# A change to a kernel

A Trainium2 kernel in raw Bass. Each change is traced through the code before it is run; then its result is given, and at the end why.

## The inputs

From the reference program:

~~~python
kernel_name = 'mk_gnn_preln_d2_gnn_r8_20d13c'
~~~

The reference program's inputs, by name, type and shape:

~~~text
x: float32 [1250, 512]
src: int32 [20000]
dst: int32 [20000]
L0_gnn_norm1_g: float32 [512]
L0_gnn_norm1_b: float32 [512]
L0_gnn_norm2_g: float32 [512]
L0_gnn_norm2_b: float32 [512]
L0_gnn_W_conv: float32 [512, 512]
L0_gnn_b_conv: float32 [512]
L0_gnn_Wq: float32 [512, 512]
L0_gnn_Wk: float32 [512, 512]
L0_gnn_Wv: float32 [512, 512]
L0_gnn_Wo: float32 [512, 512]
L0_gnn_proj: float32 [256, 64]
L1_gnn_eps: float32 []
L1_gnn_W1: float32 [512, 1024]
L1_gnn_b1: float32 [1024]
L1_gnn_g1: float32 [1024]
L1_gnn_be1: float32 [1024]
L1_gnn_W2: float32 [1024, 512]
L1_gnn_b2: float32 [512]
L1_gnn_g2: float32 [512]
L1_gnn_be2: float32 [512]
~~~

## The kernel

This version passes the check below. Parts that the changes do not touch are left out, as marked.

~~~python
from contextlib import ExitStack
import concourse.bass as bass
from concourse import mybir
F32 = mybir.dt.float32
F32R = mybir.dt.float32r
F16 = mybir.dt.float16
F8 = mybir.dt.float8e4
I32 = mybir.dt.int32
U8 = mybir.dt.uint8
ALU = mybir.AluOpType
ACT = mybir.ActivationFunctionType
AX = mybir.AxisListType
P = 128
KIB = 1024
N, D, HID, E = 1250, 512, 1024, 20000
HEADS, DH, M, MAXN = 8, 64, 256, 256
LN_EPS = BN_EPS = 1e-5
KEPS = 1e-6
T = 10
L = N // T
FB = D // P
HB = HID // P
EROW = E // L
GRAN = 32
GPR = EROW // GRAN
REACH = 8
WIDE = (GPR - 1 + REACH) * GRAN
W = 50
NW = N // W
LANE = 10
LANES = N // LANE
LPW = W // LANE
CPL = T * LANE
CODES = LPW * CPL
CHUNKS = REACH * GRAN // P
JOBS = LPW * CHUNKS
FAR = 2
PAD_DST = 2000
TILE_BASE = 1500
COLS = [(0, 450), (450, 400), (850, 400)]
NC = len(COLS)
Y_TILES = [(0, 1), (1, 2), (2, 4), (4, 6), (6, 8), (8, 10)]
Y_PIECES = [(a * L, b * L) for a, b in Y_TILES]
Y_OF = [next(j for j, (a, b) in enumerate(Y_TILES) if a <= i < b) for i in range(T)]
TILE_SHIFT, TILE_MUL = 17, 1049
# ... lines 46 to 48 left out
PARAMS = [("n1g", FB), ("n1b", FB), ("n2g", FB), ("n2b", FB), ("bc", FB),
          ("b1", HB), ("g1", HB), ("be1", HB), ("b2", FB), ("g2", FB), ("be2", FB)]
NPAR = sum(n for _, n in PARAMS)
# ... lines 52 to 54 left out
SLOTS = [s.split() for s in (
# ... lines 56 to 59 left out
SQ_AT, SPLIT_AT, H_AT = 4, 7, 7
SPARE = {"start": 18, "chosen": 7, "hT0": 3, "hT1": 2, "hT2": 3}
ROWS_AFTER = {0: (4,), 1: (5, 6), 2: (7,), 3: (8, 9)}
LONE_FROM = 8
COUNT_BANK = [t % 2 if t < LONE_FROM else 0 for t in range(NW)]
COUNT_PREV = [max((u for u in range(t) if COUNT_BANK[u] == COUNT_BANK[t]), default=None) for t in range(NW)]
LAST_IN_1 = max(t for t in range(NW) if COUNT_BANK[t])
assert len(SLOTS) == NW + 1
LAST = "A31 F2 D2 A02 A12 A22 A32 A33".split()
LAST_COLS = {"A32": (850, 300), "A33": (1150, 100)}
def unit_cols(name):
    return LAST_COLS.get(name, COLS[min(int(name[2]), NC - 1)])
A1_FIRST = [(f, c) for f in (0, 1) for c in range(NC)]
A1_REST = [(f, c) for c in range(NC) for f in (2, 3)]
FIRST_TILES = 2
PAIR_BANKS = {f"UK{g}": (2, 3) for g in range(4)} | {f"{u}{g}": (4, 5) for g in range(4) for u in ("UQ", "QT")}
LONE_BANKS = {name: bank for bank, names in enumerate((
# ... lines 77 to 80 left out
LAST_BANKS = (6, 4, 0, 1, 2, 3, 7, 5)
# ... lines 82 to 84 left out
    def take(name, bank):
        place[name] = (bank, used[bank])
        used[bank] += 1
# ... lines 88 to 97 left out
    for name, bank in zip(LAST, LAST_BANKS):
# ... lines 99 to 121 left out
    for j, bank in enumerate(END_BANKS):
# ... lines 123 to 125 left out
RAW = [name for slot in SLOTS for name in slot if name[0] == "A"]
OUT_TILES = [(0, 4), (4, 8), (8, 10)]
END_TILES = [(0, 2), (2, 4), (4, 6), (6, 8), (8, 10)]
END_ORDER, END_BANKS, END_DVE = (1, 0, 3, 2, 4), (7, 0, 1, 2, 6), (1, 3)
def out_tiles(f):
    return END_TILES if f == FB - 1 else OUT_TILES
def out_order(f):
    return END_ORDER if f == FB - 1 else range(len(OUT_TILES))
PLACE = plan_banks()
class Own:
    def __init__(self, eng, sem):
        self.eng, self.sem, self.n = eng, sem, 0
    def mark(self, ins):
        self.n += 1
        ins.then_inc(self.sem, 1)
        return self.n
    def after(self, n):
        self.eng.wait_ge(self.sem, n)
    def step(self, ins):
        self.after(self.mark(ins))
def gnn_kernel(nc, x, src, dst, params, eps, w_conv, wq, wk, wv, wo, proj, w1, w2, out):
    with ExitStack() as ctx:
        sems = {}
        def sem(name):
            if name not in sems:
                sems[name] = ctx.enter_context(nc.semaphore(name))
            return sems[name]
        def place(name, shape, dt, kib):
            pad = nc.sbuf_tensor(name + "_at", [P, int(kib * KIB)], U8)
            pad.__enter__()
            it = nc.sbuf_tensor(name, shape, dt)
            t = it.__enter__()
            it.__exit__(None, None, None)
            pad.__exit__(None, None, None)
            return t
# ... lines 161 to 167 left out
        ident = place("ident", [P, P], F32, 4.5)
# ... lines 169 to 190 left out
        st_row = place("st_row", [L, 2, 6], F32, 7.46875)
# ... lines 192 to 194 left out
        mv_row = place("mv_row", [L, T, 2], F32, 86.90625)
# ... lines 196 to 200 left out
        ln_s = place("ln_s", [L, T], F32, 87.25)
        ln_b = place("ln_b", [L, T], F32, 87.3125)
# ... lines 203 to 209 left out
        AT = place("AT", [L, T, N], F16, 8)
# ... lines 211 to 214 left out
        hT = place("hT", [P, FB, N], F32, 65)
        ring = place("ring", [P, 2, JOBS, CPL], F16, 112.75)
        S = place("S", [P, 2, JOBS, P], F16, 116.75)
# ... lines 218 to 236 left out
        HR = T
        hring = place("hring", [L, HR, D], F32, 182.25)
        x_in = [place(f"x_in{n}", [L, 2, D], F32, at) for n, at in enumerate((45, 49, 53, 57, 61))]
        def x_tile(i):
            return x_in[i // 2][:, i % 2, :]
# ... lines 242 to 261 left out
        x1 = place("x1", [L, T, D], F32, 154)
# ... lines 263 to 274 left out
        hring1 = place("hring1", [L, 3, D], F32, 146)
        first_rows = place("first_rows", [L, 2, D // 2], F32, 152)
# ... lines 277 to 281 left out
        banks = [ctx.enter_context(nc.psum_tensor(f"bank{i}", [P, 512], F32)) for i in range(8)]
        full = [sem(f"full{i}") for i in range(8)]
        free = [sem(f"free{i}") for i in range(8)]
        def open_group(eng, name):
            bank, turn = PLACE[name]
            if turn:
                eng.wait_ge(free[bank], turn)
            return banks[bank]
        def close_group(ins, name):
            ins.then_inc(full[PLACE[name][0]], 1)
        def read_group(eng, name):
            bank, turn = PLACE[name]
            eng.wait_ge(full[bank], turn + 1)
            return banks[bank]
        def free_group(ins, name):
            ins.then_inc(free[PLACE[name][0]], 1)
        def counts_of(t):
            return banks[COUNT_BANK[t]][0:L, 0:CODES].rearrange("p (d a) -> p a d", a=T)
        def at_of(A, t):
            return A[:, :, t * W:(t + 1) * W]
        def heads_of(name):
            g = int(name[2])
            return 2 * g, 2 * g + 1
        def pcol(name, k=0, n=1):
            return par[:, PAR0[name] + k:PAR0[name] + k + n]
        x_t = x.rearrange("(t l) d -> t l d", l=L)
        out_t = out.rearrange("(t l) d -> l t d", l=L)
        def load_edges(eng, a, row0, rows, width):
            e = (dst, src)[a]
            eng.dma_start(edge[row0:row0 + rows, a, 0:width],
                          bass.AP(e.tensor, e.offset + row0 * EROW, [[EROW, rows], [1, width]]))\
               .then_inc(sem(("d_dst", "d_src")[a]), 16)
        EDGE_LOADS = ((0, 112, WIDE), (112, L - 114, WIDE), (L - 2, 1, 2 * EROW), (L - 1, 1, EROW))
        def w_t(w):
            return w.rearrange("(k p) n -> p k n", p=P)
        ROWS = (slice(0, 112), slice(112, L))
        def load_x(eng, pair):
            i = 2 * pair
            for r in ROWS:
                eng.dma_start(x_in[pair][r], x_t[i:i + 2].rearrange("t l d -> l t d")[r])\
                   .then_inc(sem(f"d_x{pair}"), 16)
        def load_tile(eng, i):
            for r in ROWS:
                eng.dma_start(x_in[i // 2][r, i % 2, :], x_t[i][r]).then_inc(sem(f"d_x_{i}"), 16)
        def x_landed(eng, i):
            eng.wait_ge(sem(f"d_x_{i}" if i in (2, 3) else f"d_x{i // 2}"), 32)
        def store(eng, f, j, r):
            t0, t1 = out_tiles(f)[j]
            eng.dma_start(out_t[r, t0:t1, f * P:(f + 1) * P], x1[r, t0:t1, f * P:(f + 1) * P])\
               .then_inc(sem("d_out"), 16)
        NCONST = 10
# ... lines 333 to 377 left out
        def _(pool):
            own = Own(pool, sem("own_pool"))
            pool.memset(ones16[:], 1.0).then_inc(sem("s_ones"), 1)
            pool.iota(lane_from[:], [[LANE, LANES]], base=0, channel_multiplier=0,
                      allow_small_or_imprecise_dtypes=True).then_inc(sem("s_from"), 1)
            pool.iota(lane_base[:], [[-LANE, LANES], [0, CHUNKS]], base=-TILE_BASE // T, channel_multiplier=0,
                      allow_small_or_imprecise_dtypes=True).then_inc(sem("s_base"), 1)
            pool.memset(src_base[:], float(TILE_BASE)).then_inc(sem("s_base"), 1)
            pool.memset(tile_len[:], float(L)).then_inc(sem("s_base"), 1)
# ... lines 387 to 390 left out
            pool.iota(granule[:], [[1, GPR]], base=0, channel_multiplier=GPR,
                      allow_small_or_imprecise_dtypes=True).then_inc(c, 1)
            pool.iota(iota_code[:], [[1, CODES]], base=0, channel_multiplier=0,
                      allow_small_or_imprecise_dtypes=True).then_inc(c, 1)
            pool.memset(minus_half[:], -0.5).then_inc(c, 1)
            pool.memset(ones32[:], 1.0).then_inc(c, 1)
# ... lines 397 to 405 left out
            def row_scales(i, n, done):
                s, b = ln_s[:, i:i + n], ln_b[:, i:i + n]
                own.step(pool.tensor_tensor(s, ln_tmp[:, 0, i:i + n], minus_half[0:L, 0:n], ALU.pow))
                pool.tensor_tensor(b, ln_tmp[:, 1, i:i + n], s, ALU.mult).then_inc(done, 1)
            def inverse_root(k, done):
                pool.tensor_tensor(bn_tmp[:, 1, k:k + 1], var_eps[:, k:k + 1], minus_half[:, 0:1], ALU.pow).then_inc(done, 1)
            def batch_scales(k, n, g, b, done):
                s, t = bn_s[:, k:k + n], bn_t[:, k:k + n]
                own.step(pool.tensor_tensor(bn_tmp[:, 1, k:k + n], var_eps[:, k:k + n], minus_half[:, 0:n], ALU.pow))
                own.step(pool.tensor_tensor(s, bn_tmp[:, 1, k:k + n], g, ALU.mult))
                own.step(pool.tensor_tensor(bn_tmp[:, 0, k:k + n], mv_f[:, k:k + n, 0], s, ALU.mult))
                pool.tensor_tensor(t, b, bn_tmp[:, 0, k:k + n], ALU.subtract).then_inc(done, 1)
# ... lines 418 to 429 left out
            def normed(i):
                if i == 2:
                    pool.wait_ge(full[PLACE["G0"][0]], PLACE["G0"][1] + 1)
                if i >= 3:
                    pool.wait_ge(sem("s_hns"), i - 2)
                s, b = (bn_s, bn_t) if i else (bn_0[:, 0, :], bn_0[:, 1, :])
                pool.wait_ge(free[PLACE[f"hT{i}"][0]], PLACE[f"hT{i}"][1] + 1)
                for f in range(FB):
                    ins = pool.tensor_scalar(hn[:, i % 2, f, :], hT[:, f, i * L:(i + 1) * L], s[:, f:f + 1], b[:, f:f + 1],
                                             ALU.mult, ALU.add)
                ins.then_inc(sem("s_hn"), 1)
            pool.wait_ge(sem("s_bn0"), 2)
            for i in range(T):
                normed(i)
            for layer in range(2):
                pool.wait_ge(sem(f"s_mean_w{layer}"), 1)
                m, s = mean_w[layer], scale_w[layer]
                own.step(pool.tensor_scalar(m[:, 1:2], m[:, 0:1], 1e-30, None, ALU.add))
                pool.tensor_tensor(s[:, 0:1], m[:, 1:2], minus_half[:, 0:1], ALU.pow).then_inc(sem(f"s_scale_w{layer}"), 1)
            for f in range(FB - 1):
                pool.wait_ge(sem("s_mv2"), f + 1)
                batch_scales(f, 1, pcol("n2g", f), pcol("n2b", f), sem("s_bn2"))
            pool.wait_ge(sem("s_mv2"), FB)
            inverse_root(FB - 1, sem("s_root2"))
            def add_rows(i):
                pool.wait_ge(sem("s_hb"), i + 1)
                pool.wait_ge(sem("s_hhb"), i + 1)
                pool.tensor_tensor(x1[:, i, :], x1[:, i, :], hring1[:, i % 3, :], ALU.add).then_inc(sem("s_x1h"), 1)
            for i in range(T):
                pool.wait_ge(sem("s_mvb"), i + 1)
                row_scales(i, 1, sem("s_rsb"))
                if i >= 2:
                    add_rows(i - 2)
            add_rows(T - 2)
            add_rows(T - 1)
            n = 0
            def low_agg1(order):
                nonlocal n
                for f, ci in order:
                    c0, w = COLS[ci]
                    pool.wait_ge(sem("s_agh1"), n + 1)
                    pool.tensor_tensor(agg_lo[:, f, c0:c0 + w], aggf[:, n % 4, 0:w],
                                       agg_hi[:, f, c0:c0 + w], ALU.subtract)\
                        .then_inc(sem("s_agl1"), 1)
                    n += 1
            low_agg1(A1_FIRST)
            low_agg1(A1_REST)
            def low_z(b):
                pool.wait_ge(sem("s_ah"), b + 1)
                pool.tensor_tensor(a_lo[:, b, :], zr[:, b % 2, :], a_hi[:, b, :], ALU.subtract)\
                    .then_inc(sem("s_al"), 1)
            for b in range(HB):
                pool.wait_ge(sem("s_mvz"), b + 1)
                batch_scales(b, 1, pcol("g1", b), pcol("be1", b), sem("s_bnz"))
# ... lines 484 to 491 left out
        def _(act):
# ... lines 493 to 495 left out
            for a, name in enumerate(("d_dst", "d_src")):
                act.wait_ge(sem(name), 16 * len(EDGE_LOADS))
                act.activation(edge16[:, a, :], edge[:, a, :], ACT.Copy).then_inc(sem("s_edge16"), 1)
            def copy(o, i, scale=1.0):
                return act.activation(o, i, ACT.Copy, scale=scale)
            def rows_T(i):
                ps = read_group(act, f"hT{i}")
                free_group(copy(hT[:, :, i * L:(i + 1) * L],
                                ps[:, 0:FB * L].rearrange("p (f l) -> p f l", f=FB)), f"hT{i}")
            def rows(i):
                x_landed(act, i)
                act.wait_ge(sem("s_rs"), i + 1)
                act.activation(hring[:, i % HR, :], x_tile(i), ACT.Relu,
                               bias=ln_b[:, i:i + 1], scale=ln_s[:, i:i + 1]).then_inc(sem("s_h"), 1)
            SCALE = float(DH) ** -0.25
            def attention(name):
# ... lines 512 to 525 left out
                elif name in ("Q0", "Q1", "K0", "K1"):
                    a, f = "QK".index(name[0]), 2 * int(name[1])
                    ps = read_group(act, name)[:].rearrange("p (f n) -> p f n", f=2)
                    copy(tqk[:, a, f:f + 2, :], ps, SCALE).then_inc(sem("s_tqk"), 1)
                    free_group(act.activation(sq[:, a, f:f + 2, :], ps, ACT.Square, scale=SCALE), name)
                elif name[:2] == "MX":
# ... lines 532 to 579 left out
            def conv_weights():
                act.wait_ge(sem("d_wC"), 16)
                act.activation(sqr[:], wC[:], ACT.Square, accum_out=ssq[:]).then_inc(sem("s_ssq"), 1)
            def conv_weights_high():
                act.wait_ge(sem("s_wscale"), 1)
                act.activation(wC_hi[:], wC[:], ACT.Identity, scale=wscale[:, 0:1]).then_inc(sem("s_wch"), 1)
            def weight_squares(layer, half):
                raw_w, junk = ((w1_s, sq1), (w2_s, sq2))[layer]
                act.wait_ge(sem(f"d_w{layer + 1}{half}"), 16)
                if half:
                    act.wait_ge(sem(f"s_ssq_w{layer}"), half)
                act.activation(junk[:], raw_w[half][:], ACT.Square, accum_out=ssq_w[layer][:, half:half + 1])\
                   .then_inc(sem(f"s_ssq_w{layer}"), 1)
            def weight_mean(layer):
                name = f"F{layer + 1}"
                ps = read_group(act, name)
                copy(mean_w[layer][:, 0:1], ps[:, 0:1], 1.0 / (D * HID)).then_inc(sem(f"s_mean_w{layer}"), 1)
                act.wait_ge(sem(f"s_mean_w{layer}"), 1)
                act.sem_inc(free[PLACE[name][0]], 1)
            def weight_high(layer, half):
                act.wait_ge(sem(f"s_scale_w{layer}"), 1)
                hi, raw_w = ((w1_hi[:, 2 * half:2 * half + 2, :], w1_s), (w2_hi[:, 4 * half:4 * half + 4, :], w2_s))[layer]
                act.activation(hi, raw_w[half][:], ACT.Identity, scale=scale_w[layer][:, 0:1])\
                   .then_inc(sem(f"s_w{layer + 1}h"), 1)
            def conv_high(i):
                ps = read_group(act, f"G{i}")
                copy(hh[:, i, :], ps[0:L, :]).then_inc(sem("s_gh"), 1)
            rows(0)
            rows(1)
# ... lines 609 to 614 left out
            def counts_out(name):
                c = int(name[-1])
                c0, w = COLS[c]
                ps = read_group(act, name)
                if name[0] == "D":
                    free_group(copy(rdb[:, c0:c0 + w], ps[:, 0:w]), name)
                else:
                    n = RAW.index(name)
                    if n >= 2:
                        act.wait_ge(sem("s_raw"), n - 1)
                    free_group(copy(raw[:, n % 2, 0:w], ps[:, 0:w]), name)
            def late(name):
                return name[:2] in ("UQ", "MX")
            for t in range(len(SLOTS)):
                for name in [n for n in SLOTS[t] if not late(n)] if t else ():
                    if name == "FR":
                        ps = read_group(act, name)
                        copy(wcol[:, 0:1], ps[:, 0:1], 1.0 / D).then_inc(sem("s_fr"), 1)
                        act.wait_ge(sem("s_fr"), 1)
                        act.sem_inc(free[PLACE[name][0]], 1)
# ... lines 635 to 646 left out
                if t < NW:
                    act.wait_ge(sem("s_win"), t + 1)
                    copy(at_of(AT, t), counts_of(t)).then_inc(sem("s_at"), 1)
                if "FR" in SLOTS[t]:
                    conv_weights_high()
# ... lines 652 to 667 left out
            for f in range(FB):
                act.wait_ge(sem("s_bn2"), f + 1)
                for y0, y1 in ([(0, N)], [(0, N)], [(0, L), (L, N)], Y_PIECES[1:])[f]:
                    y = hT[:, f, y0:y1]
                    act.activation(y, y, ACT.Identity, bias=bn_t[:, f:f + 1], scale=bn_s[:, f:f + 1])\
                       .then_inc(sem("s_yna"), 1)
            def rows_T1(i):
                ps = read_group(act, f"g{i}")
                if i == 0:
                    act.wait_ge(sem("s_agg_terms"), 1)
                free_group(act.activation(hT[:, :, i * L:(i + 1) * L],
                                          ps[:, 0:FB * L].rearrange("p (f l) -> p f l", f=FB),
                                          ACT.Identity, scale=agg_terms[:, 3:4]), f"g{i}")
            ps = read_group(act, "x0")
            act.wait_ge(sem("s_x0_stats"), 1)
            copy(x1[:, 0, :], ps[0:L, :]).then_inc(sem("s_x0"), 1)
            act.wait_ge(sem("s_x0"), 1)
            act.sem_inc(free[PLACE["x0"][0]], 1)
            for i in range(T):
                act.wait_ge(sem("s_rsb"), i + 1)
                if i >= 3:
                    act.wait_ge(sem("s_x1h"), i - 2)
                    act.wait_ge(sem("s_hlb"), i - 2)
                    act.wait_ge(full[7], PLACE[f"g{i - 3}"][1] + 1)
                def normed_rows(o, columns, done):
                    act.activation(o[:, columns], x1[:, i, columns], ACT.Relu,
                                   bias=ln_b[:, i:i + 1], scale=ln_s[:, i:i + 1]).then_inc(sem(done), 1)
                if i < FIRST_TILES:
                    normed_rows(hh[:, i, :], slice(0, D // 2), "s_hh_first")
                    normed_rows(hh[:, i, :], slice(D // 2, D), "s_hhb")
                    normed_rows(hring1[:, i % 3, :], slice(0, D), "s_hb")
                else:
                    normed_rows(hring1[:, i % 3, :], slice(0, D), "s_hb")
                    normed_rows(hh[:, i, :], slice(0, D), "s_hhb")
                if i:
                    rows_T1(i - 1)
            rows_T1(T - 1)
            n = 0
            def high_agg1(order):
                nonlocal n
                for f, ci in order:
                    c0, w = COLS[ci]
                    act.wait_ge(sem("s_agf1"), n + 1)
                    copy(agg_hi[:, f, c0:c0 + w], aggf[:, n % 4, 0:w]).then_inc(sem("s_agh1"), 1)
                    n += 1
            high_agg1(A1_FIRST)
            high_agg1(A1_REST)
            def z_out(b, ci):
                c0, w = COLS[ci]
                if ci == 0 and b >= 2:
                    act.wait_ge(sem("s_al"), b - 1)
                ps = read_group(act, f"Z{b}{ci}")
                if b == ci == 0:
                    act.wait_ge(sem("s_undo"), 1)
                ins = act.activation(zr[:, b % 2, c0:c0 + w], ps[:, 0:w], ACT.Identity, bias=pcol("b1", b),
                                     scale=undo_w[0][:, 0:1])
                free_group(ins, f"Z{b}{ci}")
            def z_norm(b):
                act.wait_ge(sem("s_bnz"), b + 1)
                for c0, w in [(0, N)] if b < HB - 1 else COLS:
                    z = zr[:, b % 2, c0:c0 + w]
                    act.activation(z, z, ACT.Relu, bias=bn_t[:, b:b + 1], scale=bn_s[:, b:b + 1])\
                       .then_inc(sem("s_a"), 1)
# ... lines 731 to 737 left out
            def u_out(f, ci):
                c0, w = COLS[ci]
                ps = read_group(act, f"U{f}{ci}")
                if f == FB - 1:
                    act.wait_ge(sem("s_end_stats"), ci + 1)
                ins = act.activation(ur[:, f % 2, c0:c0 + w], ps[:, 0:w], ACT.Identity, bias=pcol("b2", f),
                                     scale=undo_w[1][:, 0:1])
                free_group(ins, f"U{f}{ci}")
            def u_norm(f):
# ... lines 747 to 749 left out
                if f == FB - 1:
                    for ci in range(NC):
                        bank, turn = PLACE[f"U{f}{ci}"]
                        act.wait_ge(free[bank], turn + 1)
                for j, (t0, t1) in enumerate(out_tiles(f)):
                    if f == FB - 1 and j in END_DVE:
# ... lines 756 to 770 left out
        def _(dve):
            own = Own(dve, sem("own_dve"))
# ... lines 773 to 779 left out
            dve.tensor_tensor(first[:, :, 0:LANES], below[:, 0:GPR, :], below[:, 1:, :], ALU.subtract)\
               .then_inc(sem("s_first"), 1)
            def row_terms(i):
                dve.tensor_scalar(ln_tmp[:, 0, i:i + 1], mv_row[:, i, 1:2], LN_EPS, None, ALU.add)
                return dve.tensor_scalar(ln_tmp[:, 1, i:i + 1], mv_row[:, i, 0:1], -1.0, None, ALU.mult)
            def row_stats(i):
                x_landed(dve, i)
                own.step(dve.bn_stats(st_row[:, i % 2, :], x_tile(i)))
                own.step(dve.bn_aggr(mv_row[:, i, :], st_row[:, i % 2, :]))
                row_terms(i).then_inc(sem("s_mv"), 1)
            for i in range(3):
                row_stats(i)
            own.step(dve.tensor_tensor(fall[:], edge[:, 0, 0:EROW], edge[:, 0, 1:EROW + 1], ALU.is_gt))
            dve.tensor_reduce(falls[:], fall[:], AX.X, ALU.max).then_inc(sem("s_falls"), 1)
            def twice(a):
                return a.unsqueeze(2).broadcast_to([P, CHUNKS * LANES, 2])
# ... lines 796 to 800 left out
            for a in range(2):
                dve.wait_ge(free[PLACE[f"chosen{a}"][0]], PLACE[f"chosen{a}"][1] + 1)
            def irregular_flag():
                ps = read_group(dve, "firsts")
                own.mark(dve.memset(from_row[:, LANES:], float(EROW * L // GRAN - 1)))
                own.mark(dve.tensor_copy(from_row[:, 0:LANES], ps[0:1, 0:LANES]))
                own.step(dve.tensor_copy(n_falls[:], ps[0:1, P:P + 1]))
                dve.sem_inc(free[PLACE["firsts"][0]], 1)
                own.step(dve.tensor_tensor(span_row[:], from_row[:, 1:], from_row[:, 0:LANES], ALU.subtract))
                own.step(dve.tensor_reduce(longest[:, 0:1], span_row[:], AX.X, ALU.max))
                own.step(dve.tensor_scalar(longest[:, 1:2], longest[:, 0:1], float(REACH - 1), None, ALU.is_gt))
                own.step(dve.tensor_tensor(irregular[:], longest[:, 1:2], n_falls[:], ALU.add))
                dve.sem_inc(sem("s_flag"), 1)
            def pairs(a):
                return a.rearrange("p (q d) -> p q d", d=2)
            def one_hots(t):
                if t >= 2:
                    dve.wait_ge(sem("s_win"), t - 1)
                jobs = slice(t * JOBS, (t + 1) * JOBS)
                for o, n, values in ((S, P, lane2), (ring, CPL, code2)):
                    shape = [P, JOBS, n // 2, 2]
                    ins = dve.tensor_tensor(o[:, t % 2].rearrange("p j (q d) -> p j q d", d=2),
                                            pairs(iota_code[:, 0:n]).unsqueeze(1).broadcast_to(shape),
                                            values[:, jobs, :].unsqueeze(2).broadcast_to(shape), ALU.is_equal)
                ins.then_inc(sem("s_hot"), 1)
            n_raw = [0]
            def attention(name):
                if name == "P":
                    ps = read_group(dve, name)
                    free_group(dve.tensor_copy(diag[:], ps[:, 0:32].rearrange("p (a n h) -> p a h n", a=2, n=2)), name)
                    dve.wait_ge(free[PLACE[name][0]], PLACE[name][1] + 1)
                elif name[:2] == "UK":
                    for j, h in enumerate(heads_of(name)):
# ... lines 834 to 863 left out
                elif name[0] == "D":
# ... lines 865 to 869 left out
                    else:
                        dve.wait_ge(free[PLACE[name][0]], PLACE[name][1] + 1)
                        ps = d
                    own.step(dve.tensor_scalar(d, ps, 1.0, wscale[:, 0:1], ALU.max, ALU.mult))
# ... lines 874 to 888 left out
            def weight_low(layer, half):
                dve.wait_ge(sem(f"s_w{layer + 1}h"), half + 1)
                lo, hi, raw_w = ((w1_lo, w1_hi, w1_s), (w2_lo, w2_hi, w2_s))[layer]
                k = raw_w[half].shape[1]
                ks = slice(k * half, k * half + k)
                dve.scalar_tensor_tensor(lo[:, ks, :], raw_w[half][:], scale_w[layer][:, 0:1], hi[:, ks, :],
                                         ALU.mult, ALU.subtract).then_inc(sem(f"s_w{layer + 1}l"), 1)
            def aggregate_terms():
                bound, inv, one_eps, scaled = (agg_terms[:, k:k + 1] for k in range(4))
                dve.wait_ge(sem("d_par"), 64)
                own.step(dve.tensor_scalar(one_eps, eps_col[:], 1.0, None, ALU.add))
                own.step(dve.scalar_tensor_tensor(bound, one_eps, -1.0, one_eps, ALU.mult, ALU.max))
                own.step(dve.tensor_scalar(bound, bound, 1.0, 32.0, ALU.max, ALU.mult))
                own.step(dve.reciprocal(inv, bound))
                own.step(dve.tensor_tensor(scaled, one_eps, inv, ALU.mult))
                dve.sem_inc(sem("s_agg_terms"), 1)
            def undo_terms():
                for layer in range(2):
                    dve.wait_ge(sem(f"s_scale_w{layer}"), 1)
                    own.mark(dve.reciprocal(undo_w[layer][:, 0:1], scale_w[layer][:, 0:1]))
                own.after(own.n)
                own.mark(dve.tensor_tensor(undo_w[0][:, 0:1], undo_w[0][:, 0:1], agg_terms[:, 0:1], ALU.mult))
                own.step(dve.tensor_tensor(undo_w[1][:, 1:2], undo_w[1][:, 0:1], undo_w[1][:, 0:1], ALU.mult))
                dve.sem_inc(sem("s_undo"), 1)
            def feature_stats(f, ci, ap):
                return dve.bn_stats(st_f[:, f, ci, :], ap)
            def tile_stats(i):
                dve.wait_ge(free[PLACE[f"hT{i}"][0]], PLACE[f"hT{i}"][1] + 1)
                for f in range(FB):
                    own.mark(dve.bn_stats(st_1[:, f, i, :], hT[:, f, i * L:(i + 1) * L]))
            def normed_parts(i):
                dve.wait_ge(sem("s_hn"), i + 1)
                if i >= 3:
                    dve.wait_ge(full[PLACE[f"G{i - 2}"][0]], PLACE[f"G{i - 2}"][1] + 1)
                own.step(dve.tensor_copy(hn_hi[:, i % 2], hn[:, i % 2]))
                dve.tensor_tensor(hn_lo[:, i % 2], hn[:, i % 2], hn_hi[:, i % 2], ALU.subtract).then_inc(sem("s_hns"), 1)
            def feature_moments(f, n=NC):
                return dve.bn_aggr(mv_f[:, f, :], st_f[:, f, 0:n].rearrange("p c s -> p (c s)"))
            def feature_terms(f, n):
                return dve.tensor_scalar(var_eps[:, f:f + n], mv_f[:, f:f + n, 1], BN_EPS, None, ALU.add)
# ... lines 929 to 932 left out
            def low_counts(t):
                with dve.If_lt(none_r, flag_r):
                    dve.wait_ge(sem("s_at"), t + 1)
                    dve.tensor_tensor(at_of(ATlo, t), counts_of(t), at_of(AT, t), ALU.subtract, saturate=False)\
                       .then_inc(sem(f"s_lo{t % 2}"), 1)
                with dve.Else():
                    dve.wait_ge(sem("s_win"), t + 1)
                    dve.sem_inc(sem(f"s_lo{t % 2}"), 1)
# ... lines 941 to 960 left out
            def conv_low(i):
                dve.wait_ge(sem("s_gh"), i + 1)
                free_group(dve.tensor_tensor(hl[:, i, :], banks[PLACE[f"G{i}"][0]][0:L, :], hh[:, i, :], ALU.subtract),
                           f"G{i}")
            units, held, att_in = [0], [], [False]
            def mean_rows(name):
# ... lines 967 to 973 left out
                if name in RAW:
                    dve.wait_ge(free[PLACE[name][0]], PLACE[name][1] + 1)
                    dve.tensor_tensor(tmp, raw[:, RAW.index(name) % 2, 0:w], rdb[:, c0:c0 + w], ALU.mult)\
                       .then_inc(sem("s_raw"), 1)
                    dve.wait_ge(sem("s_raw"), RAW.index(name) + 1)
                else:
                    ps = read_group(dve, name)
                    free_group(dve.tensor_tensor(tmp, ps[:, 0:w], rdb[:, c0:c0 + w], ALU.mult), name)
                    dve.wait_ge(free[PLACE[name][0]], PLACE[name][1] + 1)
                own.mark(dve.scalar_tensor_tensor(hT[:, f, c0:c0 + w], tmp, neg_bc[:, f:f + 1], hT[:, f, c0:c0 + w],
                                                  ALU.max, ALU.add))
# ... lines 985 to 1047 left out
            def last_scales(k, g, b, root, done, meanwhile=lambda: None):
                own.mark(dve.scalar_tensor_tensor(bn_tmp[:, 0, k:k + 1], mv_f[:, k, 0:1], -1.0, g, ALU.mult, ALU.mult))
                meanwhile()
                dve.wait_ge(root, 1)
                own.step(dve.tensor_tensor(bn_s[:, k:k + 1], bn_tmp[:, 1, k:k + 1], g, ALU.mult))
                own.step(dve.scalar_tensor_tensor(bn_t[:, k:k + 1], bn_tmp[:, 1, k:k + 1], bn_tmp[:, 0, k:k + 1], b,
                                                  ALU.mult, ALU.add))
                dve.sem_inc(done, 1)
            k, y = FB - 1, hT[:, FB - 1, 0:L]
            last_scales(k, pcol("n2g", k), pcol("n2b", k), sem("s_root2"), sem("s_bn2"))
            dve.tensor_scalar(y, y, bn_s[:, k:k + 1], bn_t[:, k:k + 1], ALU.mult, ALU.add).then_inc(sem("s_ynd"), 1)
            def first_low(i):
                dve.wait_ge(sem("s_rsb"), i + 1)
                if i == 0:
                    dve.wait_ge(sem("s_x0"), 1)
                half = slice(0, D // 2)
                own.step(dve.tensor_scalar(first_rows[:, i, :], x1[:, i, half], ln_s[:, i:i + 1], ln_b[:, i:i + 1],
                                           ALU.mult, ALU.add))
                dve.wait_ge(sem("s_hh_first"), i + 1)
                dve.scalar_tensor_tensor(hl[:, i, half], first_rows[:, i, :], 0.0, hh[:, i, half], ALU.max, ALU.subtract)\
                   .then_inc(sem("s_hl_first"), 1)
            def low_rows(i):
                dve.wait_ge(sem("s_hb"), i + 1)
                dve.wait_ge(sem("s_hhb"), i + 1)
                columns = slice(D // 2 if i < FIRST_TILES else 0, D)
                dve.tensor_tensor(hl[:, i, columns], hring1[:, i % 3, columns], hh[:, i, columns], ALU.subtract)\
                   .then_inc(sem("s_hlb"), 1)
            for i in range(T):
                if i % 5 == 0:
                    dve.wait_ge(sem(f"d_x1{i // 5}"), 32)
                ps = read_group(dve, f"x{i}")
                if i == 0:
                    dve.bn_stats(st_row[:, 0, :], ps[0:L, :]).then_inc(sem("s_x0_stats"), 1)
                    dve.wait_ge(sem("s_x0_stats"), 1)
                    own.step(dve.bn_aggr(mv_row[:, 0, :], st_row[:, 0, :]))
                    row_terms(0).then_inc(sem("s_mvb"), 1)
                    continue
                ins = dve.tensor_tensor(x1[:, i, :], ps[0:L, :], x1[:, i, :], ALU.add)
                free_group(ins, f"x{i}")
                if 0 < i <= FIRST_TILES:
                    first_low(i - 1)
                dve.wait_ge(free[PLACE[f"x{i}"][0]], PLACE[f"x{i}"][1] + 1)
                own.step(dve.bn_stats(st_row[:, i % 2, :], x1[:, i, :]))
                own.step(dve.bn_aggr(mv_row[:, i, :], st_row[:, i % 2, :]))
                row_terms(i).then_inc(sem("s_mvb"), 1)
                if i == FIRST_TILES:
                    for k in range(i):
                        low_rows(k)
                elif i > FIRST_TILES:
                    low_rows(i - 1)
            low_rows(T - 1)
            undo_terms()
            own.after(own.n)
            for k, (f, ci) in enumerate(A1_FIRST + A1_REST):
                c0, w = COLS[ci]
                if k == 0:
                    dve.wait_ge(free[7], PLACE["g9"][1] + 1)
                ps = read_group(dve, f"B{f}{ci}")
                if k >= 4:
                    dve.wait_ge(sem("s_agl1"), k - 3)
                ins = dve.scalar_tensor_tensor(aggf[:, k % 4, 0:w], ps[:, 0:w], agg_terms[:, 1:2],
                                               hT[:, f, c0:c0 + w], ALU.mult, ALU.add).then_inc(sem("s_agf1"), 1)
                dve.wait_ge(sem("s_agf1"), k + 1)
                dve.sem_inc(free[PLACE[f"B{f}{ci}"][0]], 1)
            def z_stats(b, ci):
                c0, w = COLS[ci]
                bank, turn = PLACE[f"Z{b}{ci}"]
                dve.wait_ge(free[bank], turn + 1)
                own.mark(feature_stats(b, ci, zr[:, b % 2, c0:c0 + w]))
            def z_high(b):
                dve.wait_ge(sem("s_a"), b + 1)
                dve.tensor_copy(a_hi[:, b, :], zr[:, b % 2, :]).then_inc(sem("s_ah"), 1)
# ... lines 1120 to 1150 left out
            for f in range(FB):
                for ci in range(NC):
                    c0, w = COLS[ci]
                    bank, turn = PLACE[f"U{f}{ci}"]
                    if f < FB - 1:
                        dve.wait_ge(free[bank], turn + 1)
                        own.mark(feature_stats(f, ci, ur[:, f % 2, c0:c0 + w]))
                    else:
# ... lines 1159 to 1177 left out
            for ci in range(NC):
                bank, turn = PLACE[f"U{f}{ci}"]
                dve.wait_ge(free[bank], turn + 1)
            for j in END_DVE:
                t0, t1 = END_TILES[j]
                dve.tensor_scalar(orr[:, f % 2, t0 * L:t1 * L], ur[:, f % 2, t0 * L:t1 * L], bn_s[:, f:f + 1],
                                  bn_t[:, f:f + 1], ALU.mult, ALU.add).then_inc(sem(f"s_e{j}"), 1)
            out_add(f, END_ORDER)
        @block.tensor
        def _(pe):
            def mm(o, l, r, start, stop):
                return pe.matmul(o, l, r, start=start, stop=stop, skip_group_check=True)
            def keep_busy(n, ps):
                for _ in range(n):
                    mm(ps[:, 0:COLS[0][1]], ones16[:], ones16[:, 0:1].broadcast_to([P, COLS[0][1]]), True, True)
# ... lines 1193 to 1209 left out
            def first_granules():
                pe.wait_ge(sem("s_falls"), 1)
                ps = open_group(pe, "firsts")
                for g in range(GPR):
                    mm(ps[0:1, 0:LANES], granule[0:L, g:g + 1], first[:, g, 0:LANES], g == 0, g == GPR - 1)
                close_group(mm(ps[0:1, P:P + 1], falls[:], ones16[0:L, 0:1], True, True), "firsts")
            def turn_rows(i, rows, slots, h_done, name):
                pe.wait_ge(sem(h_done), i + 1)
                ps = open_group(pe, name)
                for f in range(FB):
                    ins = pe.transpose(ps[:, f * L:(f + 1) * L], rows[:, i % slots, f * P:(f + 1) * P], ident[0:L, 0:L])
                close_group(ins, name)
            def split3(ps, w, wts, acts, ks):
                (w_hi, w_lo), (x_hi, x_lo) = wts, acts
                n = 0
                for k in ks:
                    for a, b in ((w_hi, x_hi), (w_hi, x_lo), (w_lo, x_hi)):
                        ins = mm(ps[:, 0:w], a(k), b(k), n == 0, n == 3 * len(ks) - 1)
                        n += 1
                return ins
            def aggregate(kind, blocks, ci):
                c0, w = unit_cols(f"{kind}{blocks[0]}{ci}")
                groups = []
                for f in blocks:
                    ps, fs = open_group(pe, f"{kind}{f}{ci}"), slice(f * P, (f + 1) * P)
                    groups.append((ps[:, 0:w],
                                   [(h[:, k, fs], AT[:, k, c0:c0 + w]) for k in range(T) for h in (hh, hl)],
                                   [(h[:, k, fs], ATlo[:, k, c0:c0 + w]) for k in range(T) for h in (hh, hl)]))
                for f, ins in zip(blocks, accumulate(groups)):
                    close_group(ins, f"{kind}{f}{ci}")
            hT_ready = [False]
            def released(name):
                bank, turn = PLACE[name]
                pe.wait_ge(free[bank], turn + 1)
            def low_done(windows):
                pe.wait_ge(sem("s_lo0"), (windows + 1) // 2)
                pe.wait_ge(sem("s_lo1"), windows // 2)
# ... lines 1247 to 1430 left out
            def count(ps, t, j, start, stop):
                k = j // CHUNKS
                return mm(ps[:, k * CPL:(k + 1) * CPL], S[:, t % 2, j, :], ring[:, t % 2, j, :], start, stop)
            for t in range(NW):
# ... lines 1435 to 1450 left out
                with pe.If_lt(none_r, flag_r):
                    count(ps, t, JOBS - 1, False, True).then_inc(sem("s_grp"), 1)
                    mm(ps[:, 0:CODES], zeros16[0:L, 0:1].broadcast_to([L, P]), iota_code[0:L, :], True, False)
                    far_ring = ring[0:L, t % 2].rearrange("p (j k) n -> p j (k n)", j=FAR)
                    with pe.Fori(0, EROW // FAR):
                        pe.reg_add(seen, seen, 1)
                        pe.wait_ge(sem("s_hotx"), pe.snap(seen, min_val=1, max_val=1 << 20))
                        for j in range(FAR):
                            ins = mm(ps[:, 0:CODES], S[0:L, t % 2, j, :], far_ring[:, j, :], False, False)
                        ins.then_inc(sem("s_grp"), 1)
                    mm(ps[:, 0:1], ones16[0:L, :], zeros16[0:L, 0:1], False, True).then_inc(sem("s_win"), 1)
                with pe.Else():
                    pe.sem_inc(sem("s_grp"), 1)
                    count(ps, t, JOBS - 1, False, True).then_inc(sem("s_win"), 1)
                pe.end_ifs()
            for name in SLOTS[NW] + LAST:
                attention(name)
            def agg1_rows(k):
                if k < FIRST_TILES:
                    pe.wait_ge(sem("s_hl_first"), k + 1)
                else:
                    pe.wait_ge(sem("s_hlb"), k + 1)
                for f, ci in A1_FIRST:
                    c0, w = COLS[ci]
                    name = f"B{f}{ci}"
                    ps = open_group(pe, name) if k == 0 else banks[PLACE[name][0]]
                    fs = slice(f * P, (f + 1) * P)
                    mm(ps[:, 0:w], hh[:, k, fs], AT[:, k, c0:c0 + w], k == 0, False)
                    ins = mm(ps[:, 0:w], hl[:, k, fs], AT[:, k, c0:c0 + w], False, k == T - 1)
                    if k == T - 1:
                        close_group(ins, name)
            def agg1_extra():
                pe.wait_ge(sem("s_hlb"), T)
                with pe.If_lt(none_r, flag_r):
                    for f, ci in A1_FIRST:
                        c0, w = COLS[ci]
                        fs = slice(f * P, (f + 1) * P)
                        for k in range(T):
                            for h in (hh, hl):
                                mm(banks[PLACE[f"B{f}{ci}"][0]][:, 0:w], h[:, k, fs], ATlo[:, k, c0:c0 + w], False, False)
                pe.end_ifs()
            def y_done(i, f):
                if f == FB - 1 and i == 0:
                    pe.wait_ge(sem("s_ynd"), 1)
                else:
                    pe.wait_ge(sem("s_yna"), (1, 2, 3 if i == 0 else 4, 4 + Y_OF[i])[f])
            spare = open_group(pe, "B02")
            keep_busy(6, spare)
            for i in range(T):
                ps = open_group(pe, f"x{i}")
                if i == 0:
                    pe.wait_ge(sem("d_x10"), 32)
                    mm(ps[0:L, :], ident[0:L, 0:L], x1[:, 0, :], True, False)
                for f in range(FB):
                    y_done(i, f)
                    if i == 0:
                        ins = mm(ps[0:L, f * P:(f + 1) * P], hT[:, f, 0:L], ident[:], False, f == FB - 1)
                    else:
                        ins = pe.transpose(ps[0:L, f * P:(f + 1) * P], hT[:, f, i * L:(i + 1) * L], ident[:])
                close_group(ins, f"x{i}")
                if i < 3:
                    keep_busy(6 if i else 4, spare)
                if 2 <= i < 2 + FIRST_TILES:
                    agg1_rows(i - 2)
                    turn_rows(i - 2, hring1, 3, "s_hb", f"g{i - 2}")
                elif i >= 2:
                    turn_rows(i - 2, hring1, 3, "s_hb", f"g{i - 2}")
                    agg1_rows(i - 2)
            for i in (T - 2, T - 1):
                turn_rows(i, hring1, 3, "s_hb", f"g{i}")
                if i == T - 1:
                    agg1_extra()
                agg1_rows(i)
            for ci in range(NC):
                aggregate("B", (2, 3), ci)
            pe.wait_ge(sem("s_w1l"), 2)
            for b in range(HB):
                for ci in range(NC):
                    c0, w = COLS[ci]
                    if b == 0:
                        pe.wait_ge(sem("s_agl1"), len(A1_FIRST) + 2 * (ci + 1))
                    ps = open_group(pe, f"Z{b}{ci}")
                    bs = slice(b * P, (b + 1) * P)
                    ins = split3(ps, w, (lambda k: w1_hi[:, k, bs], lambda k: w1_lo[:, k, bs]),
                                 (lambda k: agg_hi[:, k, c0:c0 + w], lambda k: agg_lo[:, k, c0:c0 + w]), range(FB))
                    close_group(ins, f"Z{b}{ci}")
            def out_rows(f, pieces):
                for j in pieces:
                    t0, t1 = out_tiles(f)[j]
                    if f < FB - 1:
                        pe.wait_ge(sem(f"s_o{j}"), f + 1)
                    else:
                        pe.wait_ge(sem(f"s_e{j}"), 1)
                    ps = open_group(pe, f"out{f}{j}")
                    for i in range(t0, t1):
                        ins = pe.transpose(ps[0:L, (i - t0) * P:(i - t0 + 1) * P],
                                           orr[:, f % 2, i * L:(i + 1) * L], ident[:])
                    close_group(ins, f"out{f}{j}")
# ... lines 1549 to 1575 left out
def kernel(**inputs):
# ... lines 1577 to 1580 left out
    def get(name):
        return _np.ascontiguousarray(inputs[name])
# ... lines 1583 to 1593 left out
    args = {k: nc.dram_tensor(k, a.shape, _mybir.dt.from_np(a.dtype), kind="ExternalInput").ap()
            for k, a in arrays.items()}
    o = nc.dram_tensor("out", (N, D), _mybir.dt.float32, kind="ExternalOutput").ap()
# ... lines 1597 to 1600 left out
~~~

## The check

Each version is built for the chip and then run in the instruction-level simulator with its race detector on. The run must end, and the outputs must be finite and agree with the reference within bounds. A version can fail by a data race, a semaphore race, a deadlock, NaN or inf, wrong values, a read of memory that it has not written, or a refusal by the build. The simulator fills memory that was never written with NaN and refuses most reads of bytes that still belong to an earlier tile.

## Change 1, to the kernel above

~~~diff
--- before.py
+++ after.py
@@ -454,6 +454,8 @@
             def add_rows(i):
                 pool.wait_ge(sem("s_hb"), i + 1)
                 pool.wait_ge(sem("s_hhb"), i + 1)
+                if i < FIRST_TILES:
+                    pool.wait_ge(sem("s_x0"), i + 1)
                 pool.tensor_tensor(x1[:, i, :], x1[:, i, :], hring1[:, i % 3, :], ALU.add).then_inc(sem("s_x1h"), 1)
             for i in range(T):
                 pool.wait_ge(sem("s_mvb"), i + 1)
@@ -678,24 +680,25 @@
                 free_group(act.activation(hT[:, :, i * L:(i + 1) * L],
                                           ps[:, 0:FB * L].rearrange("p (f l) -> p f l", f=FB),
                                           ACT.Identity, scale=agg_terms[:, 3:4]), f"g{i}")
-            ps = read_group(act, "x0")
-            act.wait_ge(sem("s_x0_stats"), 1)
-            copy(x1[:, 0, :], ps[0:L, :]).then_inc(sem("s_x0"), 1)
-            act.wait_ge(sem("s_x0"), 1)
-            act.sem_inc(free[PLACE["x0"][0]], 1)
             for i in range(T):
                 act.wait_ge(sem("s_rsb"), i + 1)
                 if i >= 3:
                     act.wait_ge(sem("s_x1h"), i - 2)
                     act.wait_ge(sem("s_hlb"), i - 2)
                     act.wait_ge(full[7], PLACE[f"g{i - 3}"][1] + 1)
+                rows_in = read_group(act, f"x{i}")[0:L, :] if i < FIRST_TILES else x1[:, i, :]
                 def normed_rows(o, columns, done):
-                    act.activation(o[:, columns], x1[:, i, columns], ACT.Relu,
+                    act.activation(o[:, columns], rows_in[:, columns], ACT.Relu,
                                    bias=ln_b[:, i:i + 1], scale=ln_s[:, i:i + 1]).then_inc(sem(done), 1)
                 if i < FIRST_TILES:
                     normed_rows(hh[:, i, :], slice(0, D // 2), "s_hh_first")
                     normed_rows(hh[:, i, :], slice(D // 2, D), "s_hhb")
-                    normed_rows(hring1[:, i % 3, :], slice(0, D), "s_hb")
+                    act.wait_ge(sem("s_first_read"), i + 1)
+                    copy(x1[:, i, :], rows_in).then_inc(sem("s_x0"), 1)
+                    act.wait_ge(sem("s_x0"), i + 1)
+                    act.sem_inc(free[PLACE[f"x{i}"][0]], 1)
+                    act.activation(hring1[:, i % 3, :], x1[:, i, :], ACT.Relu,
+                                   bias=ln_b[:, i:i + 1], scale=ln_s[:, i:i + 1]).then_inc(sem("s_hb"), 1)
                 else:
                     normed_rows(hring1[:, i % 3, :], slice(0, D), "s_hb")
                     normed_rows(hh[:, i, :], slice(0, D), "s_hhb")
@@ -1058,11 +1061,11 @@
             dve.tensor_scalar(y, y, bn_s[:, k:k + 1], bn_t[:, k:k + 1], ALU.mult, ALU.add).then_inc(sem("s_ynd"), 1)
             def first_low(i):
                 dve.wait_ge(sem("s_rsb"), i + 1)
-                if i == 0:
-                    dve.wait_ge(sem("s_x0"), 1)
                 half = slice(0, D // 2)
-                own.step(dve.tensor_scalar(first_rows[:, i, :], x1[:, i, half], ln_s[:, i:i + 1], ln_b[:, i:i + 1],
+                ps = banks[PLACE[f"x{i}"][0]]
+                own.step(dve.tensor_scalar(first_rows[:, i, :], ps[0:L, half], ln_s[:, i:i + 1], ln_b[:, i:i + 1],
                                            ALU.mult, ALU.add))
+                dve.sem_inc(sem("s_first_read"), 1)
                 dve.wait_ge(sem("s_hh_first"), i + 1)
                 dve.scalar_tensor_tensor(hl[:, i, half], first_rows[:, i, :], 0.0, hh[:, i, half], ALU.max, ALU.subtract)\
                    .then_inc(sem("s_hl_first"), 1)
@@ -1076,20 +1079,18 @@
                 if i % 5 == 0:
                     dve.wait_ge(sem(f"d_x1{i // 5}"), 32)
                 ps = read_group(dve, f"x{i}")
-                if i == 0:
-                    dve.bn_stats(st_row[:, 0, :], ps[0:L, :]).then_inc(sem("s_x0_stats"), 1)
-                    dve.wait_ge(sem("s_x0_stats"), 1)
-                    own.step(dve.bn_aggr(mv_row[:, 0, :], st_row[:, 0, :]))
-                    row_terms(0).then_inc(sem("s_mvb"), 1)
-                    continue
-                ins = dve.tensor_tensor(x1[:, i, :], ps[0:L, :], x1[:, i, :], ALU.add)
-                free_group(ins, f"x{i}")
-                if 0 < i <= FIRST_TILES:
-                    first_low(i - 1)
-                dve.wait_ge(free[PLACE[f"x{i}"][0]], PLACE[f"x{i}"][1] + 1)
-                own.step(dve.bn_stats(st_row[:, i % 2, :], x1[:, i, :]))
+                if i < FIRST_TILES:
+                    own.step(dve.bn_stats(st_row[:, i % 2, :], ps[0:L, :]))
+                else:
+                    ins = dve.tensor_tensor(x1[:, i, :], ps[0:L, :], x1[:, i, :], ALU.add)
+                    free_group(ins, f"x{i}")
+                    dve.wait_ge(free[PLACE[f"x{i}"][0]], PLACE[f"x{i}"][1] + 1)
+                    own.step(dve.bn_stats(st_row[:, i % 2, :], x1[:, i, :]))
                 own.step(dve.bn_aggr(mv_row[:, i, :], st_row[:, i % 2, :]))
                 row_terms(i).then_inc(sem("s_mvb"), 1)
+                if i == FIRST_TILES - 1:
+                    for k in range(FIRST_TILES):
+                        first_low(k)
                 if i == FIRST_TILES:
                     for k in range(i):
                         low_rows(k)
@@ -1465,12 +1466,12 @@
                 pe.end_ifs()
             for name in SLOTS[NW] + LAST:
                 attention(name)
-            def agg1_rows(k):
+            def agg1_rows(k, blocks=(0, 1)):
                 if k < FIRST_TILES:
                     pe.wait_ge(sem("s_hl_first"), k + 1)
                 else:
                     pe.wait_ge(sem("s_hlb"), k + 1)
-                for f, ci in A1_FIRST:
+                for f, ci in [(f, ci) for f, ci in A1_FIRST if f in blocks]:
                     c0, w = COLS[ci]
                     name = f"B{f}{ci}"
                     ps = open_group(pe, name) if k == 0 else banks[PLACE[name][0]]
@@ -1495,27 +1496,33 @@
                 else:
                     pe.wait_ge(sem("s_yna"), (1, 2, 3 if i == 0 else 4, 4 + Y_OF[i])[f])
             spare = open_group(pe, "B02")
-            keep_busy(6, spare)
-            for i in range(T):
+            def rows_of_x(i):
                 ps = open_group(pe, f"x{i}")
-                if i == 0:
+                if i < FIRST_TILES:
                     pe.wait_ge(sem("d_x10"), 32)
-                    mm(ps[0:L, :], ident[0:L, 0:L], x1[:, 0, :], True, False)
+                    mm(ps[0:L, :], ident[0:L, 0:L], x1[:, i, :], True, False)
                 for f in range(FB):
                     y_done(i, f)
-                    if i == 0:
-                        ins = mm(ps[0:L, f * P:(f + 1) * P], hT[:, f, 0:L], ident[:], False, f == FB - 1)
+                    if i < FIRST_TILES:
+                        ins = mm(ps[0:L, f * P:(f + 1) * P], hT[:, f, i * L:(i + 1) * L], ident[:], False, f == FB - 1)
                     else:
                         ins = pe.transpose(ps[0:L, f * P:(f + 1) * P], hT[:, f, i * L:(i + 1) * L], ident[:])
                 close_group(ins, f"x{i}")
-                if i < 3:
-                    keep_busy(6 if i else 4, spare)
-                if 2 <= i < 2 + FIRST_TILES:
-                    agg1_rows(i - 2)
-                    turn_rows(i - 2, hring1, 3, "s_hb", f"g{i - 2}")
-                elif i >= 2:
-                    turn_rows(i - 2, hring1, 3, "s_hb", f"g{i - 2}")
-                    agg1_rows(i - 2)
+            keep_busy(3, spare)
+            rows_of_x(0)
+            rows_of_x(1)
+            keep_busy(9, spare)
+            agg1_rows(0, (0,))
+            rows_of_x(2)
+            agg1_rows(0, (1,))
+            turn_rows(0, hring1, 3, "s_hb", "g0")
+            rows_of_x(3)
+            agg1_rows(1)
+            turn_rows(1, hring1, 3, "s_hb", "g1")
+            for i in range(4, T):
+                rows_of_x(i)
+                turn_rows(i - 2, hring1, 3, "s_hb", f"g{i - 2}")
+                agg1_rows(i - 2)
             for i in (T - 2, T - 1):
                 turn_rows(i, hring1, 3, "s_hb", f"g{i}")
                 if i == T - 1:
~~~

### Trace

1. The diff, hunk by hunk.
 - Pool `add_rows`: tiles 0 and 1 also wait on `s_x0`.
 - ACT: the separate x0 copy and its `s_x0_stats` wait are removed. For i<2, `rows_in` is the PSUM bank of `x{i}`. Two `hh` activations read it, then comes a wait on `s_first_read`, a copy to `x1`, the free, and an `hring1` activation from `x1`.
 - DVE `first_low`: reads the PSUM bank of `x{i}` in place of `x1`, and increments `s_first_read`.
 - DVE tile loop: tiles 0 and 1 take statistics straight from PSUM; `first_low(0)` and `first_low(1)` run after tile 1's terms.
 - PE `agg1_rows`: gains a `blocks` argument.
 - PE schedule: `rows_of_x(i)` accumulates `x1` plus hT for tiles 0 and 1, and the tile order is rewritten.

2. Pool hunk. `s_x0` is incremented once per tile by ACT, to 1 and then 2. `add_rows(0)` waits for 1 and `add_rows(1)` for 2. Pool's read-modify-write of `x1[:, i, :]` therefore follows ACT's copy. ACT's later read of `x1` for `hring1` is covered by the existing wait on `s_hb` at i+1. Closed by those two waits.

3. PE accumulation for tile 1. `mm(ps[0:L, :], ident[0:L, 0:L], x1[:, i, :], True, False)` writes 512 fp32 columns, one bank. The four hT matmuls then add with start False into 128 columns each. `d_x10` at 32 covers tiles 0 to 4 by the DVE loop's `i % 5` wait, so `x1[:, 1, :]` has landed. `y_done(1, f)` keeps the waits it had. ACT overwrites `x1[:, 1, :]` only after `read_group` of x1, hence after PE read it. The values are sound.

4. ACT operands. An activation or a copy from PSUM to SBUF is legal. `rows_in` is `bank[0:L, :]`, and the slices 0:256 and 256:512 stay inside it. `hring1` reads `x1` only after `act.wait_ge(sem("s_x0"), i + 1)`. Nothing is unwritten here.

5. Could the waits form a cycle?
 - DVE takes stats of x0, then of x1, and then runs `first_low(0)`. ACT frees x0 only after `s_first_read` reaches 1, which is after PE closes x1. PE therefore has to open x1 before x0 is freed.
 - If `PLACE` put both in one bank, `open_group` would wait on that free for ever. The deciding lines of `plan_banks` are left out, so this cannot be settled and is not relied on.
 - The rest runs through. `agg1_rows(0, (0,))` needs `s_hl_first` 1, given by DVE after `s_hh_first` 1, which ACT gives without needing `s_first_read`. ACT's `rows_T1(0)` at i=1 comes after x1 is freed. PE reaches g0 after x2 and needs `s_hb` 1.
 - Whether the new order B0, x2, B1 agrees with the turns in `PLACE` is likewise in the unseen lines.

6. Reads of the x0 bank, in order.
 - PE closes x0, so `full` rises. DVE runs `own.step(dve.bn_stats(..., ps[0:L, :]))`, then the aggregate and the terms, and increments `s_mvb` to 1.
 - Pool's `row_scales(0, 1, ...)` increments `s_rsb` to 1.
 - ACT's first read of the bank waits `s_rsb` >= 1, so it comes after DVE's statistics. This pair is ordered, and removing `s_x0_stats` is harmless for it.

7. Is ACT's read of the bank ordered with `first_low(0)`'s read?
 - ACT runs two activations from the bank: `normed_rows(hh[:, 0, :], slice(0, 256), "s_hh_first")` and the half 256:512 with `s_hhb`. Its waits before them are `s_rsb` >= 1 and full of x0.
 - DVE, after tile 1's terms, waits `s_rsb` >= 1 and runs `dve.tensor_scalar(first_rows[:, 0, :], ps[0:L, half], ...)` on the same bank. Its wait `s_hh_first` >= 1 comes after that read, not before.
 - ACT's wait `s_first_read` >= 1 comes after both `hh` activations. It orders DVE's read only before ACT's copy.
 - No semaphore joins the `hh` activations to the `tensor_scalar` in either direction. DVE's statistics of tile 1 lie in between in its own stream, but that is only elapsed time and does not wait on ACT's `hh` activations.

8. Tile 1, the same test. ACT waits `s_rsb` >= 2 and reads bank x1 twice. DVE's `first_low(1)` waits `s_rsb` >= 2 and reads bank x1, having earlier waited only `s_hh_first` >= 1, which is tile 0's. Again nothing orders the pair, and here the two engines are likely to arrive close together, both released by `s_rsb` = 2 or soon after.

9. Does read against read matter? The Trainium skill's PSUM page states that two engines on one bank and one 32-partition quadrant at once raise `PSUM_COLLISION`, ScalarE read with VectorE read included, even at disjoint columns. Rows 0:L with L = 125 touch all four quadrants in both accesses, so neither the column halves nor the quadrants separate them. The printed code orders such pairs elsewhere: the removed lines had ACT wait `s_x0_stats` before its copy, and `u_out` waits `s_end_stats` before ACT reads a bank whose name suggests DVE's statistics. In the old version `first_low` read `x1` in SBUF after `s_x0`, so no second PSUM reader existed.

10. Remaining places.
 - `agg1_rows` with `blocks` opens each of the six B groups once, at k == 0: three per call, with `fs` unaffected. Sums are unchanged.
 - `low_rows(0)` and `low_rows(1)` still run at DVE tile 2 and wait `s_hb` and `s_hhb`; for these tiles they handle columns 256:512. The first half comes from `first_rows`, computed from the same PSUM values.
 - `own.step` precedes `dve.sem_inc(sem("s_first_read"), 1)`, so that increment marks a completed read. ACT's free therefore follows both DVE's and ACT's reads, and PE's reuse of the bank is safe.
 - ACT's `s_hb`, `s_hhb` and `s_rsb` counts still go up by one per tile.

11. Weighing. The unordered pair of PSUM reads in steps 7 and 8 is present on every run of the code and is closed by no printed line. A deadlock from the bank plan is possible but rests on unseen lines. Values, memory and operands hold. The forecast is a PSUM bank conflict between ACT's `hh` activations and DVE's `first_low` on the banks of x0 and x1.

Verdict before the run: it fails with a data race (chance of passing: 20 in 100).

### Result

The version failed with a data race.

~~~text
PsumBankConflict: PSUM bank conflict (core 0): DVE READ(bank6) and the earlier Activation READ(bank6) both use PSUM bank 6, partitions 0-31, and nothing orders them: the earlier instruction is Activation instruction #162 and engine DVE is only synchronized with Activation instructions through #156.
Prior Instruction I-875 : ACT Activation out=[dt.float16@hh_set+256:[[5120, 125], [1, 256]]] in=[dt.float32@bank6_set+256:[[512, 125], [1, 256]], dt.float32@ln_b_set:[[10, 125], [1, 1]], dt.float32@ln_s_set:[[10, 125], [1, 1]], 0] func=ActivationFunctionType.Relu  update:S[s_hhb]++1
Current Instruction I-2760 : DVE TensorScalarPtr wait:S[s_rsb]>=1 out=[dt.float32@first_rows_set:[[512, 125], [1, 256]]] in=[dt.float32@bank6_set:[[512, 125], [1, 256]], dt.float32@ln_s_set:[[10, 125], [1, 1]], dt.float32@ln_b_set:[[10, 125], [1, 1]]] op0=AluOpType.mult reverse0=False op1=AluOpType.add reverse1=False apply_transpose=False is_tensor_scalar_addr=False is_scalar_tensor_tensor=False is_tensor_tensor_scan=False negate_second_output=False  update:S[own_dve]++1
~~~

## Trying a fix

Steps 7 and 8 found it: I-875 is ACT's `s_hhb` half of `hh`, I-2760 `first_low`'s `tensor_scalar`, both on bank 6; DVE knows ACT only through #156, not #162. DVE must wait for both halves before reading; tile 1 needs the same.

~~~diff
--- before.py
+++ after.py
@@ -1064,8 +1064,9 @@
                 half = slice(0, D // 2)
                 ps = banks[PLACE[f"x{i}"][0]]
+                dve.wait_ge(sem("s_hh_first"), i + 1)
+                dve.wait_ge(sem("s_hhb"), i + 1)
                 own.step(dve.tensor_scalar(first_rows[:, i, :], ps[0:L, half], ln_s[:, i:i + 1], ln_b[:, i:i + 1],
                                            ALU.mult, ALU.add))
                 dve.sem_inc(sem("s_first_read"), 1)
-                dve.wait_ge(sem("s_hh_first"), i + 1)
                 dve.scalar_tensor_tensor(hl[:, i, half], first_rows[:, i, :], 0.0, hh[:, i, half], ALU.max, ALU.subtract)\
                    .then_inc(sem("s_hl_first"), 1)
~~~

Both `hh` reads now complete before `first_low` reads the bank, and `s_first_read` still precedes ACT's copy. No cycle follows: ACT's two activations for a tile precede its wait for that tile's `s_first_read`, and tile 1 needs only the count that `first_low(0)` gives. DVE reached `first_low(0)` after reading `x1`, so the banks of x0 and x1 do not block each other. The new PE order against left-out bank turns remains a smaller risk. Chance of passing: 86 in 100.

The patched version passed the check.

The run confirms that the two waits order both `hh` reads before `first_low`'s bank read, and that the new PE order ends without deadlock; the patched version was not run on a chip. It cures the fault for both tiles. The sentence that DVE must wait first is too strong: ACT waiting for `s_first_read` before its two `hh` activations would order the same reads the other way round; that form was not run. Given up is the overlap of DVE's `tensor_scalar` with ACT's two `hh` activations. The direct PSUM reads and the new PE order stay. The printed code shows no other place to mend.

## Why change 1 failed

The rule is the one on the Trainium skill's PSUM page: ScalarE and VectorE accesses to one bank and quadrant must be ordered, reads against reads and disjoint columns included. Before the change `first_low` read `x1` in SBUF, and for tile 0 waited on `s_x0`.

The fault shows on a chip when the two reads overlap: the page measures this pairing as `PSUM_COLLISION`, and the colliding readers mostly get wrong data. How often they would overlap was not run.

The trace in hindsight. The trace's forecast was right. Step 7 decided it, with the rule in step 9.

A slip in step 10: "ACT's `s_hb`, `s_hhb` and `s_rsb` counts" is wrong for `s_rsb`, which Pool's `row_scales` increments; it does still rise by one per tile. The last sentence of step 9 is too broad: the old x0 bank had two readers, DVE's statistics and ACT's copy, ordered by `s_x0_stats`, and only tile 0's `first_low` waited on `s_x0`.

Step 5 left the bank plan open because the deciding lines of `plan_banks` are not printed. DVE reached `first_low(0)`, which follows x1's statistics while x0 is still unfreed, so x0 and x1 did not block each other. The patched version ran to its end, so the order B0, x2, B1 agrees with the turns too.

Step 8's tile 1 pair is a real second instance, not reported; in the patched version the same two waits, at i + 1, order it.

To carry over. When a change moves a read from an SBUF copy back to the PSUM bank, list every TensorE, ScalarE and VectorE access to that bank and check that waits order each pair that is on two engines and shares a 32-partition quadrant, reads against reads and disjoint columns included.
